# Layer-0 message sum: visits accumulated straight into the per-block table on the Vector engine, with placement work split anew between engines

A Trainium2 kernel in raw Bass, reviewed for correctness before it was run.

## The reference

~~~python
import numpy as np
import jax
import jax.numpy as jnp
def _softmax(x, axis=-1):
    return jax.nn.softmax(x, axis=axis)
def _gelu(x):
    return jax.nn.gelu(x, approximate=True)
def _silu(x):
    return jax.nn.silu(x)
def _sigmoid(x):
    return jax.nn.sigmoid(x)
def _layernorm(x, axis=-1, eps=1e-05):
    m = jnp.mean(x, axis=axis, keepdims=True)
    v = jnp.var(x, axis=axis, keepdims=True)
    return (x - m) / jnp.sqrt(v + eps)
def _scatter_add(tgt, idx, src, axis=0):
    return tgt.at[idx].add(src)
def _segment_sum(src, seg, n):
    return jax.ops.segment_sum(src, seg, n)
kernel_name = 'mk_gnn_preln_d2_gnn_r8_076e07'
def setup_inputs(seed: int=0):
    np.random.seed(seed)
    _w = jnp.asarray
    def _rec_inputs():
        import jax
        import jax.numpy as jnp
        _gk = jax.random.key(seed)
        x = -0.0003713 + 1 * jax.random.normal(jax.random.fold_in(_gk, 1), (6250, 256), jnp.float32)
        src = jax.random.randint(jax.random.fold_in(_gk, 2), (100000,), 0, 6250, jnp.int32)
        dst = jnp.minimum((6250 * jax.random.uniform(jax.random.fold_in(_gk, 3), (100000,)) ** 2.0).astype(jnp.int32), 49999)
        _o = jnp.argsort(dst, stable=True)
        src = src[_o]
        dst = dst[_o]
        edge_type_6 = jax.random.randint(jax.random.fold_in(_gk, 13), (100000,), 0, 6, jnp.int32)
        node_type_3 = jax.random.randint(jax.random.fold_in(_gk, 14), (6250,), 0, 3, jnp.int32)
        return (x, src, dst, edge_type_6, node_type_3)
    x, src, dst, edge_type_6, node_type_3 = _rec_inputs()
    def _L0_gnn_setup():
        import jax, jax.numpy as jnp
        import numpy as np
        N, E, D, T, R, H = (6250, 50000, 256, 3, 6, 4)
        DK = D // H
        OUT = H * DK
        LN_EPS = 1e-05
        key = jax.random.key(seed)
        ks = jax.random.split(key, 16)
        std = 0.02
        f32 = jnp.float32
        inp = {'x': jax.random.normal(ks[0], (N, D), f32), 'Wk': jax.random.normal(ks[1], (T, D, OUT), f32) * std, 'bk': jnp.zeros((T, OUT), f32), 'Wq': jax.random.normal(ks[2], (T, D, OUT), f32) * std, 'bq': jnp.zeros((T, OUT), f32), 'Wv': jax.random.normal(ks[3], (T, D, OUT), f32) * std, 'bv': jnp.zeros((T, OUT), f32), 'Wa': jax.random.normal(ks[4], (T, OUT, OUT), f32) * std, 'ba': jnp.zeros((T, OUT), f32), 'rel_pri': jnp.ones((R, H), f32), 'rel_att': jax.random.normal(ks[5], (R, H, DK, DK), f32) * (1.0 / np.sqrt(DK)), 'rel_msg': jax.random.normal(ks[6], (R, H, DK, DK), f32) * (1.0 / np.sqrt(DK)), 'skip': jnp.ones((T,), f32), 'ln_g': jnp.ones((T, OUT), f32), 'ln_b': jnp.zeros((T, OUT), f32), 'node_type': jax.random.randint(ks[7], (N,), 0, T), 'edge_src': jax.random.randint(ks[8], (E,), 0, N), 'edge_dst': jax.random.randint(ks[9], (E,), 0, N), 'edge_type': jax.random.randint(ks[10], (E,), 0, R), 'n_heads': H}
        return inp
    _L0_gnn_all = _L0_gnn_setup()
    _L0_gnn_in = {k: v for k, v in _L0_gnn_all.items() if k in ('Wk', 'bk', 'Wq', 'bq', 'Wv', 'bv', 'Wa', 'ba', 'rel_pri', 'rel_att', 'rel_msg', 'skip', 'ln_g', 'ln_b')}
    del _L0_gnn_all
    def _L1_gnn_setup():
        import jax, jax.numpy as jnp
        import numpy as np
        N = 6250
        E = 100000
        IN = 256
        H = 4
        C = 64
        NEG_SLOPE = 0.2
        BN_EPS = 1e-05
        key = jax.random.key(seed)
        ks = jax.random.split(key, 6)
        feature = jax.random.normal(ks[0], (N, IN), jnp.float32)
        edge_index = jax.random.randint(ks[1], (2, E), 0, N, dtype=jnp.int64)
        W = jax.random.normal(ks[2], (IN, H * C), jnp.float32) * 0.05
        att_src = jax.random.normal(ks[3], (H, C), jnp.float32) * 0.1
        att_dst = jax.random.normal(ks[4], (H, C), jnp.float32) * 0.1
        bias = jnp.zeros((H * C,), jnp.float32)
        gamma = jnp.ones((H * C,), jnp.float32)
        beta = jnp.zeros((H * C,), jnp.float32)
        return {'feature': feature, 'edge_index': edge_index, 'W': W, 'att_src': att_src, 'att_dst': att_dst, 'bias': bias, 'gamma': gamma, 'beta': beta}
    _L1_gnn_all = _L1_gnn_setup()
    _L1_gnn_in = {k: v for k, v in _L1_gnn_all.items() if k in ('W', 'att_src', 'att_dst', 'bias', 'gamma', 'beta')}
    del _L1_gnn_all
    return {'x': x, 'src': src, 'dst': dst, 'edge_type_6': edge_type_6, 'node_type_3': node_type_3, 'L0_gnn_Wk': _L0_gnn_in['Wk'], 'L0_gnn_bk': _L0_gnn_in['bk'], 'L0_gnn_Wq': _L0_gnn_in['Wq'], 'L0_gnn_bq': _L0_gnn_in['bq'], 'L0_gnn_Wv': _L0_gnn_in['Wv'], 'L0_gnn_bv': _L0_gnn_in['bv'], 'L0_gnn_Wa': _L0_gnn_in['Wa'], 'L0_gnn_ba': _L0_gnn_in['ba'], 'L0_gnn_rel_pri': _L0_gnn_in['rel_pri'], 'L0_gnn_rel_att': _L0_gnn_in['rel_att'], 'L0_gnn_rel_msg': _L0_gnn_in['rel_msg'], 'L0_gnn_skip': _L0_gnn_in['skip'], 'L0_gnn_ln_g': _L0_gnn_in['ln_g'], 'L0_gnn_ln_b': _L0_gnn_in['ln_b'], 'L1_gnn_W': _L1_gnn_in['W'], 'L1_gnn_att_src': _L1_gnn_in['att_src'], 'L1_gnn_att_dst': _L1_gnn_in['att_dst'], 'L1_gnn_bias': _L1_gnn_in['bias'], 'L1_gnn_gamma': _L1_gnn_in['gamma'], 'L1_gnn_beta': _L1_gnn_in['beta']}
def reference(x, src, dst, edge_type_6, node_type_3, L0_gnn_Wk, L0_gnn_bk, L0_gnn_Wq, L0_gnn_bq, L0_gnn_Wv, L0_gnn_bv, L0_gnn_Wa, L0_gnn_ba, L0_gnn_rel_pri, L0_gnn_rel_att, L0_gnn_rel_msg, L0_gnn_skip, L0_gnn_ln_g, L0_gnn_ln_b, L1_gnn_W, L1_gnn_att_src, L1_gnn_att_dst, L1_gnn_bias, L1_gnn_gamma, L1_gnn_beta):
    import jax
    import jax.numpy as jnp
    def _L0_gnn_ref(x, Wk, bk, Wq, bq, Wv, bv, Wa, ba, rel_pri, rel_att, rel_msg, skip, ln_g, ln_b, node_type, edge_src, edge_dst, edge_type, n_heads):
        import jax, jax.numpy as jnp
        import numpy as np
        N, E, D, T, R, H = (6250, 50000, 256, 3, 6, 4)
        DK = D // H
        OUT = H * DK
        LN_EPS = 1e-05
        n, d = x.shape
        r, h = rel_pri.shape
        dk = rel_att.shape[-1]
        out_dim = h * dk
        ar = jnp.arange(n)
        def typed_linear(inp_, W, b):
            y = jnp.einsum('ni,tio->tno', inp_, W) + b[:, None, :]
            return y[node_type, ar]
        k = typed_linear(x, Wk, bk).reshape(n, h, dk)
        q = typed_linear(x, Wq, bq).reshape(n, h, dk)
        v = typed_linear(x, Wv, bv).reshape(n, h, dk)
        k_rel = jnp.einsum('nhd,rhde->rnhe', k, rel_att)
        v_rel = jnp.einsum('nhd,rhde->rnhe', v, rel_msg)
        key_e = k_rel[edge_type, edge_src]
        val_e = v_rel[edge_type, edge_src]
        att = (q[edge_dst] * key_e).sum(-1) * rel_pri[edge_type] / jnp.sqrt(jnp.float32(dk))
        seg = edge_dst * r + edge_type
        S = n * r
        amax = jax.ops.segment_max(att, seg, num_segments=S)
        amax = jax.lax.stop_gradient(jnp.where(jnp.isfinite(amax), amax, 0.0))
        ex = jnp.exp(att - amax[seg])
        denom = jax.ops.segment_sum(ex, seg, num_segments=S)
        w = ex / denom[seg]
        hsum = jax.ops.segment_sum(w[:, :, None] * val_e, seg, num_segments=S)
        cnt = jax.ops.segment_sum(jnp.ones((seg.shape[0],), x.dtype), seg, num_segments=S)
        t_rel = hsum.reshape(n, r, out_dim)
        present = cnt.reshape(n, r) > 0
        nrel = jnp.maximum(present.sum(-1), 1).astype(x.dtype)
        t = (t_rel * present[..., None].astype(x.dtype)).sum(1) / nrel[:, None]
        trans = typed_linear(t, Wa, ba)
        alpha = jax.nn.sigmoid(skip)[node_type][:, None]
        out = trans * alpha + x * (1.0 - alpha)
        mu = out.mean(-1, keepdims=True)
        var = out.var(-1, keepdims=True)
        normed = (out - mu) * jax.lax.rsqrt(var + LN_EPS) * ln_g[node_type] + ln_b[node_type]
        has_msg = present.any(-1)[:, None]
        return jnp.where(has_msg, normed, x)
    def _L1_gnn_ref(feature, edge_index, W, att_src, att_dst, bias, gamma, beta):
        import jax, jax.numpy as jnp
        import numpy as np
        N = 6250
        E = 100000
        IN = 256
        H = 4
        C = 64
        NEG_SLOPE = 0.2
        BN_EPS = 1e-05
        n = feature.shape[0]
        x = (feature @ W).reshape(n, H, C)
        a_src = jnp.einsum('nhc,hc->nh', x, att_src)
        a_dst = jnp.einsum('nhc,hc->nh', x, att_dst)
        loop = jnp.arange(n, dtype=edge_index.dtype)
        src = jnp.concatenate([edge_index[0], loop])
        dst = jnp.concatenate([edge_index[1], loop])
        e = jax.nn.leaky_relu(a_src[src] + a_dst[dst], NEG_SLOPE)
        m = jax.ops.segment_max(e, dst, num_segments=n)
        ex = jnp.exp(e - m[dst])
        denom = jax.ops.segment_sum(ex, dst, num_segments=n)
        alpha = ex / denom[dst]
        msg = x[src] * alpha[:, :, None]
        out = jax.ops.segment_sum(msg, dst, num_segments=n)
        h = out.reshape(n, H * C) + bias
        mu = jnp.mean(h, axis=0)
        var = jnp.var(h, axis=0)
        h = (h - mu) * jax.lax.rsqrt(var + BN_EPS) * gamma + beta
        h = jax.nn.elu(h)
        return feature + h
    edge_index = jnp.stack([src, dst])
    h = jnp.maximum(_layernorm(x, axis=-1), 0.0)
    x = x + _L0_gnn_ref(h, L0_gnn_Wk, L0_gnn_bk, L0_gnn_Wq, L0_gnn_bq, L0_gnn_Wv, L0_gnn_bv, L0_gnn_Wa, L0_gnn_ba, L0_gnn_rel_pri, L0_gnn_rel_att, L0_gnn_rel_msg, L0_gnn_skip, L0_gnn_ln_g, L0_gnn_ln_b, node_type_3, src, dst, edge_type_6, 4)
    h = jnp.maximum(_layernorm(x, axis=-1), 0.0)
    x = x + _L1_gnn_ref(h, edge_index, L1_gnn_W, L1_gnn_att_src, L1_gnn_att_dst, L1_gnn_bias, L1_gnn_gamma, L1_gnn_beta)
    return x
_drawn_inputs = setup_inputs
def setup_inputs(seed=0):
    import zlib
    import numpy as np
    out = dict(_drawn_inputs(seed))
    spreads = {'L0_gnn_bk': (0.0, 0.8),
     'L0_gnn_bq': (0.0, 0.8),
     'L0_gnn_bv': (0.0, 0.295),
     'L0_gnn_ba': (0.0, 0.1),
     'L0_gnn_rel_pri': (1.0, 0.6),
     'L0_gnn_skip': (1.0, 0.2),
     'L0_gnn_ln_g': (1.0, 0.2),
     'L0_gnn_ln_b': (0.0, 0.1),
     'L1_gnn_bias': (0.0, 0.8),
     'L1_gnn_gamma': (1.0, 0.2),
     'L1_gnn_beta': (0.0, 0.1)}
    factors = {'L0_gnn_Wk': 8.0, 'L0_gnn_Wq': 8.0, 'L0_gnn_rel_att': 8.0}
    for name, (base, spread) in spreads.items():
        noise = np.random.default_rng([zlib.crc32(name.encode()), seed]).standard_normal(out[name].shape)
        drawn = base * np.exp(spread * noise) if base else spread * noise
        out[name] = jnp.asarray(drawn.astype(out[name].dtype))
    for name, factor in factors.items():
        out[name] = (out[name] * factor).astype(out[name].dtype)
    return out
~~~

## The kernel before

This version passed the check below.

Parts that the change does not touch are left out, as marked.

~~~python
from contextlib import ExitStack
import concourse.bass as bass
from concourse import mybir
from concourse.alu_op_type import AluOpType as ALU
P = 128
N, D, H, DK, R, T = 6250, 256, 4, 64, 6, 3
E = 100000
NB = -(-N // P)
NP = NB * P
NLAST = N - (NB - 1) * P
SUP = 2 * P
NS = 392
EP = NS * SUP
PADDST = NP - 1
NV = NS + NB - 1
VT = 4
NT = NV // VT
NC = 2 * NV
LV = NV * SUP
GR = P // H
SL = LV // GR
CT = 8
CW = NC // CT
ROW1 = D + H
MSG = D + 2 * H
BIG = 1e30
SB = 51
PADS = 5
XG = 7
HROW = D + 4
HB = 6
EARLY = 24
EPS = 1e-5
SLOPE = 0.2
assert NV % VT == 0 and LV % GR == 0 and NC % CT == 0 and EP >= E + 1 and NS % 4 == 0
F32, BF16, I32, I16 = mybir.dt.float32, mybir.dt.bfloat16, mybir.dt.int32, mybir.dt.int16
ACT = mybir.ActivationFunctionType
AX = mybir.AxisListType
ds, ts = bass.ds, bass.ts
F_DST, F_KV, F_SRC, F_REL, F_FIRST, F_LAST, NF = 0, 1, 2, 3, 4, 5, 6
# ... lines 41 to 47 left out
class Stage(ExitStack):
# ... lines 49 to 51 left out
    def sem(self, name):
        self.sems.append(self.nc.alloc_semaphore(name))
# ... lines 54 to 60 left out
def scratch(nc):
    def d(name, shape, dt=F32):
        return nc.dram_tensor(name, shape, dt, kind="Internal").ap()
# ... lines 64 to 75 left out
def consts(nc, ctx, ntype, xs):
    def sb(name, shape, dt=F32):
        return ctx.enter_context(nc.sbuf_tensor(name, shape, dt))
    c = dict(ident=sb("ident", [P, P]), identb=sb("identb", [P, P], BF16), ones=sb("ones", [P, P]),
# ... lines 80 to 82 left out
             x_in=[nc.alloc_semaphore(f"x_in{g}") for g in range(XG)], t_in=nc.alloc_semaphore("type_in"))
    sem = nc.alloc_semaphore("const_done")
# ... lines 85 to 114 left out
def order_nodes(nc, ctx):
    def sb(name, shape, dt=F32):
        return ctx.enter_context(nc.sbuf_tensor(name, shape, dt))
    return dict(tm=sb("tm", [NB, T, P]), posi=sb("tposi", [P, NB], I32), padi=sb("tpadi", [P, PADS], I32), styp=sb("styp", [1, SB], I32))
def order_edges(nc, c, dr, src, dst, etype, o, x, xs):
    EQ, EC = 125, E // 125
    PC = E // 20
    G = 8
    fields = (("dst_o", dst), ("src_o", src), ("rel_o", etype))
    with Stage(nc) as tmp:
        def sb(name, shape, dt=F32):
            return tmp.enter_context(nc.sbuf_tensor(name, shape, dt))
        cur = sb("o_cur", [EQ, 3, EC], I32)
        flag = sb("o_flag", [1, 1], I32)
        with Stage(nc) as chk:
            nxt = chk.enter_context(nc.sbuf_tensor("o_next", [EQ, EC], I32))
            down = chk.enter_context(nc.sbuf_tensor("o_down", [EQ, EC], F32))
            total = chk.enter_context(nc.sbuf_tensor("o_total", [EQ, 1], F32))
            ps = chk.enter_context(nc.psum_tensor("o_ps", [P, 512], F32))
            s_z, s_in, s_cp, s_t, s_p, s_st = (chk.sem(n) for n in ("o_z", "o_in", "o_cp", "o_t", "o_p", "o_st"))
            s_type, s_place, s_iota = (chk.sem(n) for n in ("o_type", "o_place", "o_iota"))
            def small(name, shape):
                return chk.enter_context(nc.sbuf_tensor(name, shape, F32))
# ... lines 138 to 153 left out
            ps2 = chk.enter_context(nc.psum_tensor("o_ps2", [P, 512], F32))
# ... lines 155 to 238 left out
def rank_edges(nc, dr, dst, fields, cur, EQ, EC, PC, G, tmp):
    def sb(name, shape, dt=F32):
        return tmp.enter_context(nc.sbuf_tensor(name, shape, dt))
# ... lines 242 to 318 left out
def edge_tables(nc, ctx, o):
    def keep(name, shape, dt=F32):
        return ctx.enter_context(nc.sbuf_tensor(name, shape, dt))
# ... lines 322 to 325 left out
def prepare_edges(nc, v, c, dr, src, dst, etype, o, xs, mv, scale, shift, weights, given):
    tm = o["tm"]
    Q = NS // 4
    full, rest = divmod(E, SUP)
    tail = full - 3 * Q
    with Stage(nc) as tmp:
        def sb(name, shape, dt=F32):
            return tmp.enter_context(nc.sbuf_tensor(name, shape, dt))
# ... lines 334 to 365 left out
        psum = tmp.enter_context(nc.psum_tensor("ps_prep", [P, 4, 512], F32))
# ... lines 367 to 373 left out
        with nc.Block() as block:
# ... lines 375 to 443 left out
            def _(dve):
                step = Chain(dve, sem("prep_steps"))
                tt, tsc = nc.vector.tensor_tensor, nc.vector.tensor_scalar
                GX = NB // XG
# ... lines 448 to 538 left out
            def _(act):
                GX = NB // XG
# ... lines 541 to 581 left out
WEIGHTS = (("wkv", 2 * T * 2 * D), ("wq", 2 * T * D), ("rel", 2 * 2 * R * DK), ("pri", R * H))
EARLY_ROOM = sum(n for _, n in WEIGHTS)
def projection_weights(nc, early):
    w, at = dict(w_in=nc.alloc_semaphore("pj_w_in")), 0
# ... lines 586 to 603 left out
def project(nc, c, dr, v, qs, q_back, weights, a):
    K3 = 65
    W = 2 * D
    with Stage(nc) as tmp:
        def sb(name, shape, dt=F32):
            return tmp.enter_context(nc.sbuf_tensor(name, shape, dt))
# ... lines 610 to 624 left out
        psT = tmp.enter_context(nc.psum_tensor("psT", [P, 512], F32))
        psKV = tmp.enter_context(nc.psum_tensor("psKV", [P, 512], F32))
        psQ = tmp.enter_context(nc.psum_tensor("psQ", [P, 512], F32))
        psU = tmp.enter_context(nc.psum_tensor("psU", [P, 512], F32))
        psR = tmp.enter_context(nc.psum_tensor("psR", [P, 4, 512], F32))
# ... lines 630 to 637 left out
        LO, HI = 3, 47
# ... lines 639 to 652 left out
        with nc.Block() as block:
# ... lines 654 to 670 left out
            def _(sp):
# ... lines 672 to 675 left out
                def rows_in(b, m, q):
                    if later(b, 4):
                        sp.wait_ge(tr, b - 3)
                        sp.wait_ge(id_done, b - 3)
                    sp.dma_start(hs[:, m], dr["hsort"].rearrange("(s p) d -> s p d", p=P)[ds(b, 1)].rearrange("o p d -> (o p) d")).then_inc(h_in[m], 16)
                def step(at):
                    if blk(at(3)[0]):
# ... lines 683 to 691 left out
            def _(act):
                def hidden(b, m, q):
                    act.wait_ge(tr, b + 1)
                    if later(b, 2):
                        act.wait_ge(m_done, b - 1)
                    nc.scalar.copy(hT[:, m % 2], psT[:, 0:2 * P]).then_inc(hT_done, 1)
                def rows(b, m, q):
                    act.wait_ge(m_done, b + 1)
                    if later(b):
                        act.wait_ge(tr2, b)
                    nc.scalar.copy(kv[:], psKV[:]).then_inc(kv_out, 1)
                def relations(b, m, q):
                    if later(b, 2):
# ... lines 705 to 720 left out
            def _(dve):
# ... lines 722 to 734 left out
                begin(tt(raw, raw, mid, ALU.subtract))
                nc.vector.tensor_copy(bias[64:96], raw[64:96]).then_inc(ready, 1)
                def places(b, m, q):
                    dve.wait_ge(h_in[m], 16 * (q + 1))
                    if later(b, 4):
# ... lines 740 to 742 left out
                def queries(b, m, q):
                    dve.wait_ge(m_done, b + 1)
                    if later(b, 2):
                        dve.wait_ge(q_put[m % 2], (q * 2 + m // 2) * 16)
# ... lines 747 to 773 left out
            def _(pe):
                mm = nc.tensor.matmul
                regs = [pe.alloc_register(f"kind{k}") for k in range(4)]
                def turn(b, m, q):
                    pe.wait_ge(h_in[m], 16 * (q + 1))
                    if later(b):
# ... lines 780 to 783 left out
                def product(b, m, q):
# ... lines 785 to 799 left out
                    mm(psKV[:], onesb[0:K3], of_kind(bias[0:K3], 0, W), start=False, stop=True)
                    mm(psQ[:, 0:D], onesb[0:K3], of_kind(bias[0:K3], W, W + D), start=False, stop=True).then_inc(m_done, 1)
                def turn_rows(b, m, q):
                    pe.wait_ge(kv_out, b + 1)
# ... lines 804 to 835 left out
GS = 4
SLOTS = 4 * GS
NI = NC // SLOTS
def edge_scores(nc, c, dr, v, layer, table, index, node, width, node_in, early):
    L = layer
    vcol = D if L == 0 else 0
    cols = D if L == 0 else 2 * H
    with Stage(nc) as tmp:
        def sb(name, shape, dt=F32):
            return tmp.enter_context(nc.sbuf_tensor(f"{name}{L}", shape, dt))
# ... lines 846 to 855 left out
        psB = tmp.enter_context(nc.psum_tensor(f"psB{L}", [P, 2, 512], F32))
        psD = tmp.enter_context(nc.psum_tensor(f"psD{L}", [P, 4, 512], F32))
        psX = tmp.enter_context(nc.psum_tensor(f"psX{L}", [P, 2, 512], F32))
# ... lines 859 to 864 left out
        NX = CT * (1 + (L == 1))
        with nc.Block() as block:
            @block.gpsimd
            def _(pool):
                for i in range(NI):
                    for g in range(SLOTS // GS):
                        pool.wait_ge(used, i * SLOTS + (g + 1) * GS)
                        pool.wait_ge(kept[g], 16 * (i + 1))
                        for k in range(g * GS, (g + 1) * GS):
                            nc.gpsimd.indirect_dma_start(
# ... lines 875 to 877 left out
            def _(sp):
                for s in kept:
                    sp.sem_inc(s, 16)
                with sp.Fori(0, NI) as i:
                    for g in range(SLOTS // GS):
                        for k in range(g * GS, (g + 1) * GS):
                            sp.wait_ge(got[k], 16 * (i + 1))
                        o = dr["val"].rearrange("(i k p) d -> i p k d", k=GS, p=P)[ds(i * (SLOTS // GS) + g, 1)]
                        sp.dma_start(o.rearrange("o p k d -> (o p) k d"), rows[:, g * GS:(g + 1) * GS, vcol:vcol + D]).then_inc(kept[g], 16)
                for n in range(NX):
                    a = dr["att"] if n < CT else dr["self_"]
                    sp.wait_ge(tr_out, n + 1)
                    sp.dma_start(a.rearrange("h (t c p) -> t c h p", t=CT, p=P)[n % CT], stage[:, n % 2]).then_inc(wr[n % 2], 16)
                for s in kept:
                    sp.wait_ge(s, 16 * (NI + 1))
                for s in wr:
                    sp.wait_ge(s, 16 * (NX // 2))
            @block.tensor
            def _(pe):
# ... lines 897 to 899 left out
                with pe.Fori(0, NI) as i:
# ... lines 901 to 908 left out
                    for t in range(SLOTS // 2):
                        if t + 1 < SLOTS // 2:
                            spread_places(t + 1)
                        pe.wait_ge(hot_done, i * (SLOTS // 2) + t + 1)
                        for j in range(2):
                            k = 2 * t + j
                            pe.wait_ge(prod_done, i * SLOTS + k + 1)
                            nc.tensor.matmul(psD[:, k % 4, 0:cols], hot[:, t % 2, j * P:(j + 1) * P],
                                             node[:, ds(blk[t], 1)].rearrange("p o d -> p (o d)"), start=True, stop=True).then_inc(dst_done, 1)
                for n in range(NX):
                    a = att if n < CT else own
                    if n == 0:
                        pe.wait_ge(sc_kept, 2 * NI if L == 1 else NI)
                    if n >= 2:
                        pe.wait_ge(tr_out, n - 1)
# ... lines 924 to 927 left out
            def _(act):
                act.sem_inc(off_done, 2)
                with act.Fori(0, NI) as i:
                    for t in range(SLOTS // 2):
                        V = i * (SLOTS // 2) + t
                        act.wait_ge(bc_done, V + 1)
                        nc.scalar.activation(off[:, t % 2], psB[:, t % 2, 0:SUP], ACT.Abs, bias=c["npiota"][:, 0:1]).then_inc(off_done, 1)
                        act.wait_ge(off_done, V + 3)
                        act.wait_ge(dst_done, 2 * V)
                        nc.scalar.activation(hot[:, t % 2], off[:, t % 2], ACT.Relu, bias=1.0, scale=-1.0).then_inc(hot_done, 1)
            @block.vector
            def _(dve):
# ... lines 940 to 942 left out
                with dve.Fori(0, NI) as i:
                    K = i * SLOTS
# ... lines 945 to 947 left out
                    for k in range(SLOTS):
# ... lines 949 to 956 left out
                        else:
                            nc.vector.tensor_tensor(sc[:, k], rows[:, k, D:D + H], psD[:, k % 4, 0:H], ALU.add).then_inc(sc_done, 1)
                            nc.vector.tensor_copy(own[:, :, ds(K + k, 1)].rearrange("p h o -> p (h o)"), psD[:, k % 4, H:2 * H]).then_inc(prod_done, 1)
                        if k % GS == GS - 1:
                            if L == 0:
# ... lines 962 to 982 left out
def softmax_by_relation(nc, c, dr):
    with Stage(nc) as tmp:
        def sb(name, shape, dt=F32):
            return tmp.enter_context(nc.sbuf_tensor(name, shape, dt))
# ... lines 987 to 997 left out
        psE = tmp.enter_context(nc.psum_tensor("s_psE", [P, 2, 512], F32))
        psB = tmp.enter_context(nc.psum_tensor("s_psB", [P, 2, 512], F32))
        psF = tmp.enter_context(nc.psum_tensor("s_psF", [P, 512], F32))
# ... lines 1001 to 1005 left out
        with nc.Block() as block:
# ... lines 1007 to 1016 left out
            def _(act):
                act.wait_ge(f_in, 16 * (H + 1))
                def masks(n):
                    r = n % R
                    if n:
                        act.wait_ge(placed, min(n, R))
                        act.wait_ge(same, n)
                    nc.scalar.activation(mk[:], rel[:], ACT.Abs, scale=-1.0, bias=c["iota"][:, r:r + 1]).then_inc(far, 1)
                    act.wait_ge(far, n + 1)
                    if n >= 2:
                        act.wait_ge(used, n - 1)
                    nc.scalar.activation(eq[n % 2][:], mk[:], ACT.Relu, bias=1.0, scale=-1.0).then_inc(same, 1)
                    if n < R:
                        nc.scalar.activation(mk[:], mk[:], ACT.Copy, scale=-BIG).then_inc(mask, 1)
                for n in range(R + 1):
                    masks(n)
                act.wait_ge(s_below, 1)
                nc.scalar.activation(att[:], att[:], ACT.Exp).then_inc(s_ex, 1)
                nc.scalar.activation(sel[:], rel[:], ACT.Relu, bias=1.0, scale=0.0).then_inc(s_set, 1)
                for n in range(R + 1, 2 * R):
                    masks(n)
# ... lines 1038 to 1065 left out
            def _(dve):
# ... lines 1067 to 1109 left out
                def total(n, ahead=None):
# ... lines 1111 to 1119 left out
                    if ahead is not None:
                        rows(ahead)
                    dve.wait_ge(same, n + 1)
                    dve.wait_ge(s_set, 1 if n < R else 2)
                    nc.vector.copy_predicated(sel[:], eq[b][:].bitcast(I16), x[b][:]).then_inc(used, 1)
# ... lines 1125 to 1143 left out
                    pair(n)
                dve.wait_ge(used, 2 * R)
                step(nc.vector.reciprocal(sel[:], sel[:]))
                tt(att[:], att[:], sel[:], ALU.mult).then_inc(s_w, 1)
def sum_messages(nc, c, dr, v, layer, weights, nh, acc):
    L = layer
    width = D + nh
    V8 = SLOTS // 2
    with Stage(nc) as tmp:
        def sb(name, shape, dt=F32):
            return tmp.enter_context(nc.sbuf_tensor(f"{name}{L}", shape, dt))
        def sem(name):
            return tmp.sem(f"{name}{L}")
        win = sb("win", [CW, 2, nh, P])
        w = sb("wgt", [P, NC, nh])
        rows = sb("vrows", [P, SLOTS, D])
        wv = sb("wv", [P, SLOTS, width])
        hot = sb("vhot", [P, SLOTS, P])
        far = sb("vfar", [P, GS, P])
        run = sb("run", [P, V8, MSG])
        psW = tmp.enter_context(nc.psum_tensor(f"psW{L}", [P, 2, 1024], F32))
        psM = tmp.enter_context(nc.psum_tensor(f"psM{L}", [P, 4, 512], F32))
        w_in = [sem("w_in0_"), sem("w_in1_")]
        loaded = [sem(f"loaded{g}_") for g in range(4)]
        wv_done = [sem("wv_even_"), sem("wv_odd_")]
        w_tr, w_out, ww_done, hot_done, far_done, last_hot, m_done, run_done, kept = map(sem, (
            "w_tr", "w_out", "ww_done", "vhot_done", "vfar_done", "vhot_last", "m_done", "run_done", "sum_kept"))
        NG = SLOTS // GS
        def weigh(engine, ops, i, g):
            engine.wait_ge(loaded[g], 16 * (i + 1))
            engine.wait_ge(m_done, i * V8 + 2 * g + 2)
            ops.tensor_tensor(
                wv[:, g * GS:(g + 1) * GS, 0:D].rearrange("p k (h d) -> p k h d", h=H),
                rows[:, g * GS:(g + 1) * GS].rearrange("p k (h d) -> p k h d", h=H),
                w[:, ts(i * NG + g, GS), 0:H].unsqueeze(3).to_broadcast([P, GS, H, DK]), ALU.mult).then_inc(wv_done[g % 2], 1)
        with nc.Block() as block:
            @block.sync
            def _(sp):
                for t in range(CT):
                    if t >= 2:
                        sp.wait_ge(w_tr, t - 1)
                    sp.dma_start(win[:, t % 2], weights.rearrange("h (t c p) -> t c h p", t=CT, p=P)[t]).then_inc(w_in[t % 2], 16)
                with sp.Fori(0, NI) as i:
                    for g in range(NG):
                        sp.wait_ge(wv_done[g % 2], i * (NG // 2) + g // 2 + 1)
                        o = dr["val"].rearrange("(i k p) d -> i p k d", k=GS, p=P)[ds(i * NG + g, 1)]
                        sp.dma_start(rows[:, g * GS:(g + 1) * GS], o.rearrange("o p k d -> (o p) k d")).then_inc(loaded[g], 16)
            @block.scalar
            def _(act):
                act.sem_inc(kept, V8)
                act.wait_ge(w_out, CT)
                def beside(i, g):
                    act.wait_ge(m_done, i * V8 + 2 * g + 2)
                    nc.scalar.copy(wv[:, g * GS:(g + 1) * GS, D:width], w[:, ts(i * NG + g, GS)]).then_inc(ww_done, 1)
                regs = [act.alloc_register(f"sblk{t}") for t in range(4)]
                def keep(i, visits):
                    if visits[0] % 4 == 0:
                        act.load(regs, v["blk"][0:1, ds(i * V8 + visits[0], 4)])
                    for t in visits:
                        V = i * V8 + t
                        blk = act.snap(regs[t % 4], min_val=0, max_val=NB - 1)
                        act.wait_ge(run_done, V + 5)
                        act.wait_ge(kept, V + V8)
                        nc.scalar.copy(acc[:, ds(blk, 1)].rearrange("p o d -> p (o d)"), run[:, t]).then_inc(kept, 1)
                def places(i):
                    g = NG - 1
                    for k in range(GS):
                        ins = nc.scalar.activation(far[:, k], c["iota"][:], ACT.Abs, scale=-1.0, bias=v["dr"][:, ds(i * SLOTS + (g * GS + k), 1)])
                    ins.then_inc(far_done, 1)
                    act.wait_ge(far_done, i + 1)
                    act.wait_ge(m_done, i * V8 + 2 * g + 2)
                    nc.scalar.activation(hot[:, g * GS:(g + 1) * GS], far[:], ACT.Relu, bias=1.0, scale=-1.0).then_inc(last_hot, 1)
                def turn(i, first=False):
                    for g in range(NG):
                        if g == 2:
                            places(i)
                        beside(i, g)
                        if g >= 2:
                            keep(i, (2 * g - 4, 2 * g - 3))
                        elif not first:
                            keep(i - 1, (2 * g + 4, 2 * g + 5))
                turn(0, True)
                with act.Fori(1, NI) as i:
                    turn(i)
                keep(NI - 1, range(4, V8))
            @block.gpsimd
            def _(pool):
                pool.sem_inc(wv_done[1], NG // 2)
                pool.wait_ge(w_out, CT)
                with pool.Fori(0, NI) as i:
                    for g in range(1, NG, 2):
                        pool.wait_ge(hot_done, i * (NG - 1) + min(g + 1, NG - 1))
                        weigh(pool, nc.gpsimd, i, g)
            @block.tensor
            def _(pe):
                pe.sem_inc(m_done, V8)
                for t in range(CT):
                    pe.wait_ge(w_in[t % 2], 16 * (t // 2 + 1))
                    if t >= 2:
                        pe.wait_ge(w_out, t - 1)
                    for h in range(nh):
                        ins = nc.tensor.transpose(psW[:, t % 2, h * P:h * P + CW], win[:, t % 2, h], c["ident"][0:CW, 0:CW])
                    ins.then_inc(w_tr, 1)
                with pe.Fori(0, NI) as i:
                    for t in range(V8):
                        if t % 2 == 0:
                            if t // 2 < NG - 1:
                                pe.wait_ge(hot_done, i * (NG - 1) + t // 2 + 1)
                            else:
                                pe.wait_ge(last_hot, i + 1)
                            pe.wait_ge(wv_done[t // 2 % 2], (i + 1) * (NG // 2) + t // 4 + 1)
                            pe.wait_ge(ww_done, i * NG + t // 2 + 1)
                        pe.wait_ge(run_done, i * V8 + t + 1)
                        for j in range(2):
                            ins = nc.tensor.matmul(psM[:, t % 4, 0:width], hot[:, 2 * t + j], wv[:, 2 * t + j], start=(j == 0), stop=(j == 1))
                        ins.then_inc(m_done, 1)
            @block.vector
            def _(dve):
                dve.sem_inc(wv_done[0], NG // 2)
                for t in range(CT):
                    dve.wait_ge(w_tr, t + 1)
                    nc.vector.tensor_copy(w[:, t * CW:(t + 1) * CW].rearrange("p c h -> p h c"),
                                          psW[:, t % 2].rearrange("p (h c) -> p h c", c=P)[:, 0:nh, 0:CW]).then_inc(w_out, 1)
                dve.sem_inc(run_done, 3)
                nc.vector.memset(run[:], 0.0).then_inc(run_done, 1)
                dve.wait_ge(w_out, CT)
                def add(i, t):
                    V = i * V8 + t
                    dve.wait_ge(m_done, V + 1 + V8)
                    dve.wait_ge(run_done, V + 4)
                    dve.wait_ge(kept, V + 1)
                    nc.vector.scalar_tensor_tensor(out=run[:, t, 0:width], in0=run[:, (t - 1) % V8, 0:width], scalar=v["same"][:, ds(V, 1)],
                                                   in1=psM[:, t % 4, 0:width], op0=ALU.mult, op1=ALU.add).then_inc(run_done, 1)
                def places(i, g):
                    dve.wait_ge(m_done, i * V8 + 2 * g + 2)
                    nc.vector.tensor_tensor(hot[:, g * GS:(g + 1) * GS], c["iota"][:].unsqueeze(1).to_broadcast([P, GS, P]),
                                            v["dr"][:, ts(i * NG + g, GS)].unsqueeze(2).to_broadcast([P, GS, P]),
                                            ALU.is_equal).then_inc(hot_done, 1)
                def turn(i, first=False):
                    for g in range(0, NG, 2):
                        weigh(dve, nc.vector, i, g)
                        places(i, g)
                        if g + 1 < NG - 1:
                            places(i, g + 1)
                        if g:
                            for t in range(4):
                                add(i, t)
                        elif not first:
                            for t in range(4, V8):
                                add(i - 1, t)
                turn(0, True)
                with dve.Fori(1, NI) as i:
                    turn(i)
                for t in range(V8 - 4, V8):
                    add(NI - 1, t)
def node_layer(nc, c, dr, v, xs, acc, scale, shift, a):
    W1 = D + 2 * H
    K3 = 64 + T
    MB = 8
    with Stage(nc) as tmp:
        def sb(name, shape, dt=F32):
            return tmp.enter_context(nc.sbuf_tensor(name, shape, dt))
        def sem(name):
            return tmp.sem(name)
        wa = sb("wa", [P, 2, T, D])
        w = sb("wlin", [P, 2, W1])
        wT = sb("w1T", [P, 2, D])
        am = sb("attm", [P, 2, 2 * H])
        raw = sb("l_raw", [96, 3 * D])
        rest = sb("l_rest", [96, 3 * D])
        mid = sb("l_mid", [96, 3 * D], BF16)
        gb = sb("l_gb", [96, 3 * D], BF16)
# ... lines 1316 to 1336 left out
        psA, psB, psC, psT, psU, psP = (tmp.enter_context(nc.psum_tensor(n, [P, 512], F32))
# ... lines 1338 to 1348 left out
        LO, HI = 5, 47
# ... lines 1350 to 1365 left out
        with nc.Block() as block:
            @block.sync
            def _(sp):
# ... lines 1369 to 1386 left out
                def store(b, par):
                    sp.wait_ge(out_done, b + 1)
                    sp.dma_start(dr["x1t"][ts(b, P), :], out[:, par]).then_inc(kept[par], 16)
                for b in range(MB):
                    mask_rows(b)
# ... lines 1392 to 1395 left out
                sp.wait_ge(part_done, 1)
                sp.dma_start(dr["nodeb"].rearrange("b p d -> p b d"), part[:].rearrange("p b s n -> p b (s n)")).then_inc(kept[1], 16)
                sp.wait_ge(kept[0], 16 * (NB // 2 + 1))
                sp.wait_ge(kept[1], 16 * (NB // 2 + 1))
            @block.gpsimd
            def _(pool):
# ... lines 1402 to 1427 left out
            def _(act):
                act.wait_ge(gt, 16)
                nc.scalar.activation(gate[:], gate[:], ACT.Exp, scale=-1.0).then_inc(gt, 1)
                act.wait_ge(pre, 1)
                def message(b, q):
                    if later(b) and later(b - 1):
                        act.wait_ge(tr, b - 1)
                    nc.scalar.activation(msg[:, q], row(acc, b), ACT.Copy, scale=col(inv, b)).then_inc(copied, 1)
                def step(j, par, half):
                    b, q = j - 3, (par + 1) % 2
                    if blk(b):
                        act.wait_ge(tr1, b + 1)
                        if later(b):
                            act.wait_ge(p_done, b)
                        nc.scalar.copy(hT1[:], psU[:, 0:2 * P]).then_inc(hT1_done, 1)
                    b, q = j + 1, (par + 1) % 2
                    if blk(b):
                        act.wait_ge(tr, b + 1)
                        if later(b) and later(b - 1):
                            act.wait_ge(masked, (b - 1) * T)
                        nc.scalar.copy(hT[:, q], psT[:, 0:2 * P]).then_inc(hT_done, 1)
                    if blk(j + 2):
                        message(j + 2, par)
                    b, q = j - 1, (par + 1) % 2
                    if blk(b):
                        act.wait_ge(mix, M1 * (b + 1))
                        nc.scalar.activation(d1[:, q:q + 1], m1[:, q, 1:2], ACT.Sqrt, bias=c["eps"][:, 0:1]).then_inc(sq1, 1)
                    b, q = j - 3, (par + 1) % 2
                    if blk(b):
                        act.wait_ge(p_done, b + 1)
                        if isinstance(b, int):
                            if b >= 2:
                                act.wait_ge(kept[q], 16 * (b // 2))
                        else:
                            act.wait_ge(kept[q], 16 * (half - 2 + par))
                        nc.scalar.copy(score[:, ds(b, 1)].rearrange("p o n -> p (o n)"), psP[:, D:W1])
                        nc.scalar.copy(out[:, q], psP[:, 0:ROW1]).then_inc(out_done, 1)
                    b, q = j - 2, par
                    if blk(b):
                        act.wait_ge(x_done, M2 * (b + 1))
                        nc.scalar.activation(d2[:, q:q + 1], m2[:, q, 1:2], ACT.Sqrt, bias=c["eps"][:, 0:1]).then_inc(sq2, 1)
                        act.wait_ge(norm2, 2 * (b + 1))
                        if later(b) and later(b - 1):
                            act.wait_ge(sum_done, b - 1)
                        nc.scalar.activation(h1[:, q], x1[:, q], ACT.Relu, bias=f2[:, q:q + 1], scale=r2[:, q:q + 1]).then_inc(h1_done, 1)
                    b, q = j + 1, (par + 1) % 2
                    if blk(b):
# ... lines 1475 to 1477 left out
                        nc.scalar.activation(hk[:, q], row(xs, b), ACT.Relu, bias=col(hkb, b), scale=col(hks, b))
                        nc.scalar.activation(hn[:, q], row(xs, b), ACT.Relu, bias=col(hnb, b), scale=col(hns, b)).then_inc(hk_done, 1)
                message(0, 0)
                sweep(act, step)
            @block.tensor
            def _(pe):
# ... lines 1484 to 1493 left out
                ins.then_inc(watt, 1)
                def turn(b, q):
                    if later(b):
                        pe.wait_ge(hT_done, b)
# ... lines 1498 to 1501 left out
                def update(b, q):
# ... lines 1503 to 1505 left out
                    for t in range(T):
                        pe.wait_ge(masked, b * T + (t + 1))
                        for g in range(2):
                            mm(half, hTm[:, q, t, g * P:(g + 1) * P], wa[:, g, t], start=(t == 0 and g == 0), stop=False)
                    mm(half, kinds[0:K3, ds(b, 1)].rearrange("k o p -> k (o p)"), gb[0:K3, 0:D], start=False, stop=True).then_inc(a_done, 1)
                def gains(b):
                    if later(b):
                        pe.wait_ge(x_done, M2 * (b - 1) + 3)
                    mm(psC[:], kinds[0:K3, ds(b, 1)].rearrange("k o p -> k (o p)"), gb[0:K3, D:3 * D], start=True, stop=True).then_inc(c_done, 1)
                def step(j, par, half):
                    b, q = j + 1, (par + 1) % 2
# ... lines 1517 to 1639 left out
CH = 16
CV = CH // 2
NCH = NC // CH
NBUF = 3
GRP = 4
NGRP = CH // GRP
HT = H * CH
CS = CH + 1
SPL = 3
def attend_layer1(nc, c, dr, v):
    with Stage(nc) as tmp:
        def sb(name, shape, dt=F32):
            return tmp.enter_context(nc.sbuf_tensor(name, shape, dt))
# ... lines 1653 to 1674 left out
        psD = tmp.enter_context(nc.psum_tensor("g_psD", [P, CH, SPL, 2 * H], F32))
        psZ = tmp.enter_context(nc.psum_tensor("g_psZ", [P, 512], F32))
        psY = tmp.enter_context(nc.psum_tensor("g_psY", [P, 512], F32))
        psW = tmp.enter_context(nc.psum_tensor("g_psW", [P, 512], F32))
        psM = tmp.enter_context(nc.psum_tensor("g_psM", [P, 4, 512], F32))
# ... lines 1680 to 1702 left out
        with nc.Block() as block:
# ... lines 1704 to 1714 left out
            def _(sp):
# ... lines 1716 to 1720 left out
                def nodes(i):
# ... lines 1722 to 1724 left out
                    for u in range(2):
                        sp.load(regs, v["blk"][0:1, CV * i + 4 * u:CV * i + 4 * u + 4])
                        for k in range(4):
                            at = sp.snap(regs[k], min_val=0, max_val=NB - 1)
                            sp.dma_start(ndt[:, i % 2, 4 * u + k], dr["nodeb"][ds(at, 1)].rearrange("o p d -> (o p) d")).then_inc(nd_in[i % 2], 16)
                def row_flags(i):
                    if i >= 2:
# ... lines 1732 to 1737 left out
                def save(i, u):
                    sp.wait_ge(run_done, CV * i + 4 * (u + 1))
                    sp.dma_start(sums[2 * i + u], run[:, 4 * u:4 * u + 4]).then_inc(saved[u], 16)
                sp.wait_ge(init, 5)
                for i in range(-2, NCH):
# ... lines 1743 to 1757 left out
            def _(act):
                def places_of_edges(i, g):
                    n = NGRP * i + g
                    for k in range(GRP):
                        K = i * CH + g * GRP + k
                        ins = nc.scalar.activation(far[:, n % 2, k], c["iota"][:], ACT.Abs, scale=-1.0, bias=v["dr"][:, K:K + 1])
                        if k == GRP - 1:
                            ins.then_inc(far_done, 1)
                    act.wait_ge(far_done, n + 1)
                    if i:
                        act.wait_ge(sum_done, CV * (i - 1) + 2 * g + 2)
                        if g == 0 and i > 1:
                            act.wait_ge(ff_done, i - 1)
                    nc.scalar.activation(hot[:, g * GRP:(g + 1) * GRP], far[:, n % 2], ACT.Relu, bias=1.0, scale=-1.0).then_inc(hot_done, 1)
                def entering(i):
                    act.wait_ge(cf_done, i + 1)
# ... lines 1774 to 1778 left out
                def weights(i):
                    act.wait_ge(d_done, i + 1)
                    nc.scalar.activation(rows[:, i % NBUF, :, D:MSG], dl[:], ACT.Exp).then_inc(exp_done, 1)
                    if i:
                        act.wait_ge(df_done, 2 * i)
                        nc.scalar.activation(fx[:], fx[:], ACT.Exp).then_inc(fx_done, 1)
                        act.wait_ge(wv_done, NGRP * i)
                    nc.scalar.activation(psW[:, 0:HT].rearrange("p (t h) -> p t h", h=H), dl[:, :, 0:H], ACT.Exp).then_inc(wt_done, 1)
                for i in range(-2, NCH):
# ... lines 1788 to 1796 left out
            def _(pe):
# ... lines 1798 to 1831 left out
                def older(i):
                    pe.wait_ge(f_done, i)
                    pe.wait_ge(hot_done, NGRP * i + 1)
                    if i > 1:
                        pe.wait_ge(rs_done, 2 * (i - 1))
                    nc.tensor.matmul(factor, hot[0:1, 0], fx[0:1], start=True, stop=True).then_inc(ff_done, 1)
                def scatter(i, g):
                    pe.wait_ge(hot_done, NGRP * i + g + 1)
                    pe.wait_ge(wv_done, NGRP * i + g + 1)
                    pe.wait_ge(own_done, i + 1)
                    for t in (2 * g, 2 * g + 1):
                        V = CV * i + t
                        if V >= 4:
                            pe.wait_ge(run_done, V - 3)
                        for j in range(2):
                            ins = nc.tensor.matmul(psM[:, V % 4, 0:MSG], hot[:, 2 * t + j], rows[:, i % NBUF, 2 * t + j],
# ... lines 1848 to 1873 left out
            def _(dve):
# ... lines 1875 to 1963 left out
                def add(i, t):
                    V = CV * i + t
# ... lines 1966 to 2013 left out
def finish(nc, c, dr, v, xs, a, out):
    with Stage(nc) as tmp:
        def sb(name, shape, dt=F32):
            return tmp.enter_context(nc.sbuf_tensor(name, shape, dt))
# ... lines 2018 to 2034 left out
        psS = tmp.enter_context(nc.psum_tensor("psS", [P, 3, 512], F32))
# ... lines 2036 to 2188 left out
_INS = ['x', 'src', 'dst', 'edge_type_6', 'node_type_3', 'L0_gnn_Wk', 'L0_gnn_bk', 'L0_gnn_Wq', 'L0_gnn_bq',
# ... lines 2190 to 2192 left out
def program(nc, out, a):
    with ExitStack() as ctx:
        def sb(name, shape, dt=F32):
            return ctx.enter_context(nc.sbuf_tensor(name, shape, dt))
# ... lines 2197 to 2205 left out
        q_back = nc.alloc_semaphore("q_back")
        v = edge_tables(nc, ctx, places)
        with nc.sbuf_tensor("early", [P, EARLY_ROOM], F32) as early:
            weights = projection_weights(nc, early)
            prepare_edges(nc, v, c, dr, src, dst, etype, places, xs, mv, scale, shift, weights, a)
            with nc.sbuf_tensor("qs", [P, NB, D], F32) as qs:
# ... lines 2212 to 2214 left out
        with nc.sbuf_tensor("acc", [P, NB, MSG], F32) as acc:
# ... lines 2216 to 2219 left out
def kernel(**inputs):
# ... lines 2221 to 2225 left out
    for name in _INS:
        a = np.ascontiguousarray(inputs[name])
        arrays[f"in_{name}"] = a
        args[name] = nc.dram_tensor(f"in_{name}", a.shape, mybir.dt.from_np(a.dtype), kind="ExternalInput").ap()
    out = nc.dram_tensor("out_0", (N, D), F32, kind="ExternalOutput").ap()
# ... lines 2231 to 2234 left out
~~~

## The change

The message-sum stage used to keep a running sum per visit in a ring, scaled by `same`, and a Scalar-engine copy then stored it in `acc`. The new version zeroes `acc` once on GpSimd and lets the Vector engine add each visit's PSUM result directly into the block that the visit belongs to, using a block number loaded into a register. The ring, its copies and their semaphores disappear. The freed Scalar time takes over a second group of one-hot placements, and GpSimd starts its weighting after both of the Vector engine's.

~~~diff
--- before.py
+++ after.py
@@ -1158,17 +1158,16 @@
         w = sb("wgt", [P, NC, nh])
         rows = sb("vrows", [P, SLOTS, D])
         wv = sb("wv", [P, SLOTS, width])
         hot = sb("vhot", [P, SLOTS, P])
-        far = sb("vfar", [P, GS, P])
-        run = sb("run", [P, V8, MSG])
+        far = sb("vfar", [P, 2, GS, P])
         psW = tmp.enter_context(nc.psum_tensor(f"psW{L}", [P, 2, 1024], F32))
         psM = tmp.enter_context(nc.psum_tensor(f"psM{L}", [P, 4, 512], F32))
         w_in = [sem("w_in0_"), sem("w_in1_")]
         loaded = [sem(f"loaded{g}_") for g in range(4)]
         wv_done = [sem("wv_even_"), sem("wv_odd_")]
-        w_tr, w_out, ww_done, hot_done, far_done, last_hot, m_done, run_done, kept = map(sem, (
-            "w_tr", "w_out", "ww_done", "vhot_done", "vfar_done", "vhot_last", "m_done", "run_done", "sum_kept"))
+        w_tr, w_out, ww_done, hot_done, far_done, late_hot, m_done, added, zeroed = map(sem, (
+            "w_tr", "w_out", "ww_done", "vhot_done", "vfar_done", "vhot_late", "m_done", "added", "sum_zeroed"))
         NG = SLOTS // GS
         def weigh(engine, ops, i, g):
             engine.wait_ge(loaded[g], 16 * (i + 1))
             engine.wait_ge(m_done, i * V8 + 2 * g + 2)
@@ -1189,52 +1188,36 @@
                         o = dr["val"].rearrange("(i k p) d -> i p k d", k=GS, p=P)[ds(i * NG + g, 1)]
                         sp.dma_start(rows[:, g * GS:(g + 1) * GS], o.rearrange("o p k d -> (o p) k d")).then_inc(loaded[g], 16)
             @block.scalar
             def _(act):
-                act.sem_inc(kept, V8)
                 act.wait_ge(w_out, CT)
                 def beside(i, g):
                     act.wait_ge(m_done, i * V8 + 2 * g + 2)
                     nc.scalar.copy(wv[:, g * GS:(g + 1) * GS, D:width], w[:, ts(i * NG + g, GS)]).then_inc(ww_done, 1)
-                regs = [act.alloc_register(f"sblk{t}") for t in range(4)]
-                def keep(i, visits):
-                    if visits[0] % 4 == 0:
-                        act.load(regs, v["blk"][0:1, ds(i * V8 + visits[0], 4)])
-                    for t in visits:
-                        V = i * V8 + t
-                        blk = act.snap(regs[t % 4], min_val=0, max_val=NB - 1)
-                        act.wait_ge(run_done, V + 5)
-                        act.wait_ge(kept, V + V8)
-                        nc.scalar.copy(acc[:, ds(blk, 1)].rearrange("p o d -> p (o d)"), run[:, t]).then_inc(kept, 1)
-                def places(i):
-                    g = NG - 1
+                def places(i, u):
+                    g = NG // 2 + u
                     for k in range(GS):
-                        ins = nc.scalar.activation(far[:, k], c["iota"][:], ACT.Abs, scale=-1.0, bias=v["dr"][:, ds(i * SLOTS + (g * GS + k), 1)])
+                        ins = nc.scalar.activation(far[:, u, k], c["iota"][:], ACT.Abs, scale=-1.0, bias=v["dr"][:, ds(i * SLOTS + (g * GS + k), 1)])
                     ins.then_inc(far_done, 1)
-                    act.wait_ge(far_done, i + 1)
+                    act.wait_ge(far_done, i * 2 + u + 1)
                     act.wait_ge(m_done, i * V8 + 2 * g + 2)
-                    nc.scalar.activation(hot[:, g * GS:(g + 1) * GS], far[:], ACT.Relu, bias=1.0, scale=-1.0).then_inc(last_hot, 1)
-                def turn(i, first=False):
-                    for g in range(NG):
-                        if g == 2:
-                            places(i)
-                        beside(i, g)
-                        if g >= 2:
-                            keep(i, (2 * g - 4, 2 * g - 3))
-                        elif not first:
-                            keep(i - 1, (2 * g + 4, 2 * g + 5))
-                turn(0, True)
-                with act.Fori(1, NI) as i:
-                    turn(i)
-                keep(NI - 1, range(4, V8))
+                    nc.scalar.activation(hot[:, g * GS:(g + 1) * GS], far[:, u], ACT.Relu, bias=1.0, scale=-1.0).then_inc(late_hot, 1)
+                with act.Fori(0, NI) as i:
+                    beside(i, 0)
+                    beside(i, 1)
+                    places(i, 0)
+                    beside(i, 2)
+                    places(i, 1)
+                    beside(i, 3)
             @block.gpsimd
             def _(pool):
                 pool.sem_inc(wv_done[1], NG // 2)
+                nc.gpsimd.memset(acc[:], 0.0).then_inc(zeroed, 1)
                 pool.wait_ge(w_out, CT)
                 with pool.Fori(0, NI) as i:
-                    for g in range(1, NG, 2):
-                        pool.wait_ge(hot_done, i * (NG - 1) + min(g + 1, NG - 1))
-                        weigh(pool, nc.gpsimd, i, g)
+                    pool.wait_ge(wv_done[0], (i + 1) * (NG // 2) + 2)
+                    weigh(pool, nc.gpsimd, i, 1)
+                    weigh(pool, nc.gpsimd, i, 3)
             @block.tensor
             def _(pe):
                 pe.sem_inc(m_done, V8)
                 for t in range(CT):
@@ -1246,15 +1229,15 @@
                     ins.then_inc(w_tr, 1)
                 with pe.Fori(0, NI) as i:
                     for t in range(V8):
                         if t % 2 == 0:
-                            if t // 2 < NG - 1:
-                                pe.wait_ge(hot_done, i * (NG - 1) + t // 2 + 1)
+                            if t // 2 < NG // 2:
+                                pe.wait_ge(hot_done, i * 2 + t // 2 + 1)
                             else:
-                                pe.wait_ge(last_hot, i + 1)
+                                pe.wait_ge(late_hot, i * 2 + t // 2 - 1)
                             pe.wait_ge(wv_done[t // 2 % 2], (i + 1) * (NG // 2) + t // 4 + 1)
                             pe.wait_ge(ww_done, i * NG + t // 2 + 1)
-                        pe.wait_ge(run_done, i * V8 + t + 1)
+                        pe.wait_ge(added, i * V8 + t + 1)
                         for j in range(2):
                             ins = nc.tensor.matmul(psM[:, t % 4, 0:width], hot[:, 2 * t + j], wv[:, 2 * t + j], start=(j == 0), stop=(j == 1))
                         ins.then_inc(m_done, 1)
             @block.vector
@@ -1263,39 +1246,47 @@
                 for t in range(CT):
                     dve.wait_ge(w_tr, t + 1)
                     nc.vector.tensor_copy(w[:, t * CW:(t + 1) * CW].rearrange("p c h -> p h c"),
                                           psW[:, t % 2].rearrange("p (h c) -> p h c", c=P)[:, 0:nh, 0:CW]).then_inc(w_out, 1)
-                dve.sem_inc(run_done, 3)
-                nc.vector.memset(run[:], 0.0).then_inc(run_done, 1)
+                dve.sem_inc(added, 4)
                 dve.wait_ge(w_out, CT)
+                dve.wait_ge(zeroed, 1)
+                regs = [dve.alloc_register(f"sblk{t}") for t in range(4)]
+                def blocks(i, t):
+                    dve.load(regs, v["blk"][0:1, ds(i * V8 + t, 4)])
                 def add(i, t):
                     V = i * V8 + t
+                    blk = dve.snap(regs[t % 4], min_val=0, max_val=NB - 1)
                     dve.wait_ge(m_done, V + 1 + V8)
-                    dve.wait_ge(run_done, V + 4)
-                    dve.wait_ge(kept, V + 1)
-                    nc.vector.scalar_tensor_tensor(out=run[:, t, 0:width], in0=run[:, (t - 1) % V8, 0:width], scalar=v["same"][:, ds(V, 1)],
-                                                   in1=psM[:, t % 4, 0:width], op0=ALU.mult, op1=ALU.add).then_inc(run_done, 1)
+                    dve.wait_ge(added, V + 4)
+                    own = acc[:, ds(blk, 1), 0:width].rearrange("p o d -> p (o d)")
+                    nc.vector.tensor_tensor(own, own, psM[:, t % 4, 0:width], ALU.add).then_inc(added, 1)
                 def places(i, g):
                     dve.wait_ge(m_done, i * V8 + 2 * g + 2)
                     nc.vector.tensor_tensor(hot[:, g * GS:(g + 1) * GS], c["iota"][:].unsqueeze(1).to_broadcast([P, GS, P]),
                                             v["dr"][:, ts(i * NG + g, GS)].unsqueeze(2).to_broadcast([P, GS, P]),
                                             ALU.is_equal).then_inc(hot_done, 1)
                 def turn(i, first=False):
-                    for g in range(0, NG, 2):
-                        weigh(dve, nc.vector, i, g)
-                        places(i, g)
-                        if g + 1 < NG - 1:
-                            places(i, g + 1)
-                        if g:
-                            for t in range(4):
-                                add(i, t)
-                        elif not first:
-                            for t in range(4, V8):
-                                add(i - 1, t)
+                    weigh(dve, nc.vector, i, 0)
+                    if not first:
+                        blocks(i - 1, 4)
+                        add(i - 1, 4)
+                    weigh(dve, nc.vector, i, 2)
+                    places(i, 0)
+                    if not first:
+                        add(i - 1, 5)
+                    places(i, 1)
+                    if not first:
+                        add(i - 1, 6)
+                        add(i - 1, 7)
+                    blocks(i, 0)
+                    for t in range(4):
+                        add(i, t)
                 turn(0, True)
                 with dve.Fori(1, NI) as i:
                     turn(i)
-                for t in range(V8 - 4, V8):
+                blocks(NI - 1, 4)
+                for t in range(4, V8):
                     add(NI - 1, t)
 def node_layer(nc, c, dr, v, xs, acc, scale, shift, a):
     W1 = D + 2 * H
     K3 = 64 + T
~~~

## The check

The check is the build for the chip, then a run in the instruction-level simulator with its race detector on. The run must end, and the outputs must be finite and agree with the reference within bounds. The ways it can end:

A. it passes
B. a data race: two accesses to the same memory (SBUF, PSUM or DRAM) that nothing orders, a PSUM bank conflict among them
C. a semaphore race: a wait that different increments can meet, or an increment or clear that is not ordered with a wait and can change what the wait sees
D. deadlock or hang: instructions wait on each other for ever, whether the build finds the cycle, the simulator stops, or the run times out
E. NaN or inf turns up in an output or on the way
F. wrong values: finite, but they differ from the reference by more than the check allows
G. a read of memory that was never written or still holds another tile's data, or an access out of bounds
H. the build refuses the kernel: no space, an operand or instruction that the hardware rules do not allow, or a check of the builder such as low-precision accumulation
I. the chip stops the program with an error

## The review, before the run

Constants: NV = 440, NC = 880, NI = 55, V8 = 8, NG = 4. Even groups are weighed by DVE and odd ones by GpSimd. One-hots for groups 0 and 1 come from DVE, those for groups 2 and 3 from ACT.

**`acc`.** GpSimd writes it once with `nc.gpsimd.memset(acc[:], 0.0).then_inc(zeroed, 1)`, and DVE waits `zeroed` before any add. Each add reads and writes one block. `dve.wait_ge(added, V + 4)` with an initial 4 means that all V earlier adds have completed, so successive adds to one block are ordered. The memset covers all 264 columns, so columns past `width` hold 0 as before. The memset runs early in the block and may land on memory of an earlier stage. The old code already relied on block ends for such reuse.

**Meaning.** The old result was `run*same + psM`, with the last copy winning. The new one is the plain sum over a block's visits. NV = NS + NB - 1 is the length of a staircase over supertiles and blocks, so a block's visits are consecutive and unique. The two agree, in the same fp32 order. The code that builds `same` and `blk` is not shown, which leaves a small doubt.

**`psM`.** PE waits `added >= V+1`, so add V-4 has finished before bank V%4 is rewritten. DVE waits `m_done >= V+9`, with 8 given at the start. No bank is shared in flight.

**`hot`.** `hot_done` rises by 2 per trip, and PE waits 2i+1 and 2i+2. `late_hot` also rises by 2, and `i * 2 + t // 2 - 1` gives 2i+1 and 2i+2. Each writer waits `m_done >= 8i+2g+2`, which means the previous trip's two visits of that group are done.

**`far`.** Two halves; `far_done` waits are 2i+1 and 2i+2. Overwriting half 0 in trip i+1 follows ACT's wait for half 1 of trip i, whose Abs was issued after the Relu that read half 0. `places_of_edges` in the passing kernel uses the same alternation.

**`wv`, `rows`.** `wv_done[0]` is 2 + 2i + 2 after both DVE weighings of trip i, exactly the GpSimd wait `(i + 1) * (NG // 2) + 2`. The SP reload waits and the PE waits are unchanged and still match. `ww_done` still rises four times per trip, in group order.

**Deadlock.**
- In DVE turn i, `weigh(i,2)` needs visits 4 and 5 of trip i-1. Those need only adds 0 and 1 of that trip, done at the end of turn i-1.
- Visits 6 and 7 need adds 2 and 3, also done there.
- `add(i,0)` needs PE visit 8i, which needs `added >= 8i+1`, that is add(i-1,4), issued earlier in turn i.
- Visits 2 and 3 of trip i need GpSimd's group 1, which waits for `weigh(i,2)`. That precedes the final four adds.
- ACT's `places(i,1)` waits for all of trip i-1, and no visit of that trip needs ACT work from trip i.
- The first turn runs on the initial counts, and the tail adds visits 4 to 7 of the last trip.

**Registers.** `blocks` loads four values. Each `add` snaps after its load, and `blocks(i, 0)` comes after add(i-1,7). The last index is 439 < 440. This moves the old ACT pattern to DVE.

**Operand legality.** One PSUM input and one SBUF input, both from partition 0. Input and output alias exactly.

**Least trusted place:** `acc[:, ds(blk, 1), 0:width].rearrange("p o d -> p (o d)")`. With four heads, `width` is 260 while the row is 264, so the merged dims are not contiguous. The outer count is 1, though, and the passing `"o p k d -> (o p) k d"` view of `dr["val"]` merges an equally mismatched size-1 dim under a runtime index. It should build.

**Space.** `far` grows by 2 KiB per partition and `run` frees 8448 bytes. PSUM is unchanged.

Chances: A 88%, B 3%, C 1%, D 2%, E 0.5%, F 2%, G 1%, H 2%, I 0.5%.

Forecast: A

## The result

The version passed the check. It also gave the right result on a Trainium2 chip.

## Why

No run with a part left out is shown, so the explanation rests on reading the code together with the pass in the simulator and on the chip.

**Adds into one block.** A block's visits can follow one another, so an add may read the words that the previous add just wrote. The Trainium skill's VectorE page says that back-to-back operations on that engine do not make such a read safe without a semaphore.

The order comes from `dve.wait_ge(added, V + 4)` after `dve.sem_inc(added, 4)`. Add V starts only when all V earlier adds have completed. Without that wait nothing in the code would order the read (not run).

The initial 4 matters as well. The old code gave 3 and got the fourth from the `run` memset. With the memset gone and 3 kept, add 0 would wait for 4 while nothing else raises `added`, and the stage would stop (not run).

**Starting value.** Each add reads `acc`, so `acc` must hold zeros first. GpSimd does `nc.gpsimd.memset(acc[:], 0.0).then_inc(zeroed, 1)`, and DVE does `dve.wait_ge(zeroed, 1)` before any add. Dropping that wait would leave the memset and the first adds, on two engines, unordered (not run).

**Same meaning as before.** The old form was `run*same + psM`, with the last copy of a block winning. The new form adds every visit to its block. They agree when a block's visits are consecutive and `same` is 0 at the first visit of such a run and 1 at the rest. The code that fills `same` and `blk` is left out above; the pass supports this for the inputs used.

**PSUM banks.** PE waits `added >= i * V8 + t + 1`. With 4 given, visit V is written only after add V-4, the last reader of bank V % 4. DVE waits `m_done >= V + 1 + V8` with 8 given, so it reads after that visit's second matmul.

**One-hots.**
- `hot_done` and `late_hot` each rise by 2 per trip. PE waits 2i+1 and 2i+2 on the first. On the second, `i * 2 + t // 2 - 1` gives 2i+1 and 2i+2 for t = 4 and 6.
- Keeping the old `i + 1` for the late groups would let that wait pass early in later trips, leaving PE to the `ww_done` wait, whose copy ACT issues behind the Relu (not run).
- Each half of `far` is rewritten only after ACT has waited for the other half's later Abs, issued behind the Relu that read it.

**Registers.** Only four block numbers are held. `blocks(i, 0)` stands after `add(i - 1, 7)`. Moved above `add(i - 1, 5)`, it would give visits 5 to 7 the block numbers of visits 1 to 3 of the next trip (not run).

**No cycle.** In DVE's turn i, the code order is weigh 0, add(i-1,4), weigh 2, the places with adds 5 to 7, then adds 0 to 3 of trip i.
- GpSimd's group 1 of trip i waits for `wv_done[0]` at 2i+4, which weigh 2 supplies. Weigh 2 stands before adds 2 and 3 of trip i, which need group 1's visits.
- SP loads group 2 of trip i after GpSimd's group 1 of trip i-1. That waits on DVE's weigh 2 of turn i-1, one turn earlier in DVE's code.
- PE's visit 8i waits for add(i-1,4), which stands earlier in turn i than add(i,0).

**Not settled.** The call site, and so `nh`, is left out above. Nothing shown measures whether the change is faster.

## On a chip

A simulator pass alone leaves open whether same-engine read-after-write and PE/DVE bank timing hold on silicon; the Trainium skill's VectorE page supports the first concern, and the `added` and `m_done` waits in the code address both. Here the chip run gave the right result too, though one run does not cover every timing or input.

## The review in hindsight

The forecast was right. The step that decided it was counting `added` from its initial 4: "all V earlier adds have completed, so successive adds to one block are ordered", together with the same count read from PE's side for the four banks. The turn-by-turn deadlock trace then closed the reordering of DVE's and GpSimd's work.

Two small gaps remain. "With four heads, `width` is 260" takes `nh` from a call that is left out; the argument about the size-1 middle dim holds for either width. The deadlock part also did not follow SP's in-order loads through GpSimd's new, later start; the review only called those waits unchanged and still matching. That chain leads back to DVE's preceding turn, so it makes no cycle.

## What to carry to other kernels

When a ring of partial sums is replaced by adding in place, check at least three things: the target is zeroed and waited for, each add waits for the completion of the one before it on the same engine, and the initial semaphore count is redone when an instruction that supplied part of it is removed. When groups of work move between engines, recompute each wait formula from the new increments per trip. Then walk each engine's code order for a cycle, in-order loaders included.
